# A change to a kernel

A Trainium2 kernel in raw Bass. Each change is traced through the code before it is run; then its result is given, and at the end why.

## The inputs

From the reference program:

~~~python
kernel_name = 'mk_vit_tower_d1_tok_img768_r4_30b605'
~~~

The reference program's inputs, by name, type and shape:

~~~text
x: float32 [64, 3, 128, 128]
L0_tok_Wq: float32 [64, 768, 192]
L0_tok_bq: float32 [64, 192]
L0_tok_Wk: float32 [64, 768, 192]
L0_tok_bk: float32 [64, 192]
L0_tok_Wv: float32 [64, 768, 192]
L0_tok_bv: float32 [64, 192]
L0_tok_ln_g: float32 [192]
L0_tok_ln_b: float32 [192]
L0_tok_p1_w: float32 [768, 192]
L0_tok_p1_b: float32 [192]
L0_tok_w0: float32 [192, 768]
L0_tok_b0: float32 [768]
L0_tok_w1: float32 [768, 768]
L0_tok_b1: float32 [768]
L0_tok_w2: float32 [768, 768]
L0_tok_b2: float32 [768]
L0_tok_w3: float32 [768, 768]
L0_tok_b3: float32 [768]
L0_tok_w4: float32 [768, 192]
L0_tok_b4: float32 [192]
L0_tok_p2_w: float32 [192, 192]
L0_tok_p2_b: float32 [192]
L0_attn_ln_in_g: float32 [192]
L0_attn_ln_in_b: float32 [192]
L0_attn_Wk: float32 [768, 192]
L0_attn_Wv: float32 [768, 192]
L0_attn_Wq: float32 [768, 192]
L0_attn_km_w1: float32 [48, 192]
L0_attn_km_b1: float32 [48]
L0_attn_km_w2: float32 [768, 48]
L0_attn_km_b2: float32 [768]
L0_attn_vm_w1: float32 [48, 192]
L0_attn_vm_b1: float32 [48]
L0_attn_vm_w2: float32 [768, 48]
L0_attn_vm_b2: float32 [768]
L0_attn_qm_w1: float32 [48, 192]
L0_attn_qm_b1: float32 [48]
L0_attn_qm_w2: float32 [768, 48]
L0_attn_qm_b2: float32 [768]
L0_attn_lnk_g: float32 [64]
L0_attn_lnk_b: float32 [64]
L0_attn_lnv_g: float32 [64]
L0_attn_lnv_b: float32 [64]
L0_attn_lnq_g: float32 [64]
L0_attn_lnq_b: float32 [64]
L0_attn_Wo: float32 [192, 768]
L0_attn_lr_scale: float32 [12]
L0_attn_Wg: float32 [192, 192]
L0_attn_bg: float32 [192]
L0_ffn_W1: float32 [128, 192]
L0_ffn_b1: float32 [128]
L0_ffn_W2: float32 [192, 128]
L0_ffn_b2: float32 [192]
L0_ffn_Wo: float32 [192, 192]
L0_ffn_bo: float32 [192]
L0_ffn_gamma: float32 [192]
L0_ffn_beta: float32 [192]
~~~

## The kernel

This version passes the check below. Parts that the changes do not touch are left out, as marked.

~~~python
import concourse.bass as bass
from concourse import mybir
from contextlib import ExitStack
F32 = mybir.dt.float32
F32R = mybir.dt.float32r
ALU = mybir.AluOpType
ACT = mybir.ActivationFunctionType
AX = mybir.AxisListType.X
P = 128
BATCH = 64
NPATCH = 64
INF = 768
CH = INF // P
ATT = 192
# ... lines 15 to 19 left out
HEADS = 12
# ... lines 21 to 24 left out
MOD = ATT // 4
R2 = ATT - P
AUG = R2 + MOD + 1
INNER = 128
BLK = 16
NBLK = P // BLK
SEQ = 64
BPS = SEQ // BLK
HH = HEADS // 2
BLK_PITCH = BLK * SEQ + BLK
HEAD_PITCH = NBLK * BLK_PITCH
EPS = 1e-5
NORM_AT = 500
MOD_PAIR = R2 + MOD
PIECE_BANK = (4, 7, 6, 0, 0, 1)
PIECE_NTH = (3, 1, 4, 2, 5, 6)
RAW_NTH = (2, 1, 4, 3, 5, 6)
PIECES = [(0, 512, 0), (512, 256, 0), (768, 256, 1), (1024, 512, 1), (1536, 512, 2), (2048, 256, 2)]
SIGNALS = """
# ... lines 44 to 48 left out
 att_bias_ready powers_set probs_zero prec_ready region_ready fold_ready fold_mm
 hp_in0 hp_in1 cstat_ready cvar_ready c1 c2 c3 c4 c5 crstd_ready x_ready xh_ready xT_mm xlin_copied xgate_copied
 mod_mm mod_ready gate_mm gate_ready xr_hi xr_ready
 piece_mm raw_ready sq_ready ssq_ready rs_var rs_ready kq_ready vs_ready
# ... lines 53 to 55 left out
 wo_mm hr_in0 hr_in1 gated_ready h2_ready tstat_ready tvar_ready t_eps t_rstd y2_ready h2b_ready
 y2T_mm y2T_ready f1_mm f1_ready f2_mm f2_ready fsq_ready f_eps f_rstd fg_ready res_ready out0 out1
# ... lines 58 to 77 left out
def build(nc, d, out):
    with ExitStack() as ctx:
        def sb(name, shape, dt=F32):
            return ctx.enter_context(nc.sbuf_tensor(name, shape, dt))
        S = {n: ctx.enter_context(nc.semaphore(n)) for n in SIGNALS}
        PS = ctx.enter_context(nc.psum_tensor("PS", [P, 8, 512], F32))
        n_dram = nc.dram_tensor("n_scratch", (HEADS * HEAD_PITCH,), F32, kind="Internal").ap()
        i_dram = nc.dram_tensor("i_scratch", (HEADS, NBLK, BLK, BLK), F32, kind="Internal").ap()
        h_dram = nc.dram_tensor("h_scratch", (BATCH, NPATCH, ATT), F32, kind="Internal").ap()
        cst = sb("cst", [P, 2 * P + 3 * SEQ + 2])
        ident = cst[:, 0:P]
        mask_n, mask_a, mask_e = [cst[:, P + i * SEQ:P + (i + 1) * SEQ] for i in range(3)]
        head_ones = cst[:, P + 3 * SEQ:P + 3 * SEQ + 2]
        same_head = cst[:, P + 3 * SEQ + 2:2 * P + 3 * SEQ + 2]
        vecs = sb("vecs", [P, 16])
        lnv_g, lnv_b, half_g, shift = [vecs[:, i:i + 1] for i in range(11, 15)]
        lnin_g1, lnin_g2, lnin_b1, lnin_b2 = [vecs[:, i:i + 1] for i in range(4)]
        lnk_g, lnk_b, lnq_g, lnq_b = [vecs[:, i:i + 1] for i in range(4, 8)]
        ffn_b1 = vecs[:, 8:9]
        att_bias = sb("att_bias", [HALF, 4])
        mod_bias = sb("mod_bias", [P, 2])
        tok_g = sb("tok_g", [P, ATT])
        gamma = sb("gamma", [P, ATT])
        beta = sb("beta", [P, ATT])
        ffn_bias = sb("ffn_bias", [P, ATT])
        ffn_b2 = sb("ffn_b2", [HALF, 2])
        ffn_b2w = sb("ffn_b2w", [HALF, 2, P])
        ffn_mean = sb("ffn_mean", [P, 4])
        lrs = sb("lrs", [P, HEADS + HH])
        lr = sb("lr", [P, HEADS + HH])
        beta_h = sb("beta_h", [P, HEADS + HH])
        spread = sb("spread", [P, P])
# ... lines 110 to 122 stand in the diff
        cw_hi = sb("cw_hi", [P, 2, ALL], F32R)
        cw_lo = sb("cw_lo", [P, 2, ALL], F32R)
        region = sb("region", [P, 31600])
        used = {"first": 0, "second": 0}
        def part(phase, parts, *dims):
            size = 1
            for n in dims:
                size *= n
            ap = region[0:parts, used[phase]:used[phase] + size]
            used[phase] += size
            assert used[phase] <= 31600, used
            if len(dims) == 2:
                ap = ap.rearrange("p (a b) -> p a b", a=dims[0])
            if len(dims) == 3:
                ap = ap.rearrange("p (a b c) -> p a b c", a=dims[0], b=dims[1])
            if len(dims) == 4:
                ap = ap.rearrange("p (a b c e) -> p a b c e", a=dims[0], b=dims[1], c=dims[2])
            return ap
        wt = [part("first", P, 2, 3, CH, ATT) for _ in range(2)]
        xt = [part("first", P, CH, P) for _ in range(2)]
        qk_bias = [part("first", HALF, 2, 4) for _ in range(2)]
        bv = [part("first", P, ATT) for _ in range(2)]
        qk = part("first", P, 2 * ATT)
        v = [part("first", P, ATT) for _ in range(2)]
        qkT = part("first", HALF, 4, P)
        rmax = part("first", P, 1)
# ... lines 149 to 172 left out
        chain_b = sb("chain_b", [P, 3, HC])
        p2a = sb("p2a", [HALF, ATT])
        p2b = sb("p2b", [HALF + 1, ATT])
        b4r = sb("b4r", [HALF + 1, ATT])
        powers = sb("powers", [P, 6, GROUPS])
        cw = chain_w[1].rearrange("p a b -> p (a b)").rearrange("p (k n) -> p k n", k=2)
        cw_sum = sb("cw_sum", [P, 2, GROUPS])
        cw_mean = sb("cw_mean", [P, 2, GROUPS])
# ... lines 181 to 187 left out
        x_aug = part("second", P, 4, P)
        xg1 = part("second", P, P)
        xg2 = part("second", R2 + 1, P)
        gate = [part("second", P, ATT) for _ in range(4)]
        raw = part("second", P, ALL)
        sq = part("second", P, ALL)
        ssq = part("second", P, GROUPS)
        rs_var = part("second", P, GROUPS)
        rs = part("second", P, GROUPS)
        kq = part("second", P, 2 * KD)
        vs = [part("second", P, KD) for _ in range(2)]
        kqT = part("second", P, HH, 2, P)
        ksq = part("second", P, HH, P)
        norm = part("second", P, 6, HEADS)
        rhs = [part("second", P, KD) for _ in range(2)]
        nscale = part("second", P, HEADS, SEQ)
        nmat = [part("second", P, HEADS, SEQ) for _ in range(2)]
        amat = [part("second", P, HEADS, SEQ) for _ in range(2)]
        dT = part("second", P, HEADS, SEQ)
        blocks = part("second", NBLK * HEADS, BLK, BLK)
        inv = part("second", NBLK * HEADS, BLK, BLK)
        prod = part("second", NBLK * HEADS, 512)
        mid = part("second", NBLK * HEADS, 64)
        eT = part("second", P, HEADS, SEQ)
        y, c1, z, c = [part("second", P, KD) for _ in range(4)]
        outT = part("second", P, HH, P)
        gated = part("second", P, ATT)
        h2 = part("second", P, ATT)
        h2b = part("second", P, ATT)
        tstat = part("second", P, 6)
        tvar = part("second", P, 2)
# ... lines 219 to 225 stand in the diff
        fg = part("second", P, ATT)
        res = [part("second", P, ATT) for _ in range(2)]
        xr_hi, xr_lo = [[sb(f"{name}{i}", [P, 4, P], F32R) for i in range(2)] for name in ("xr_hi", "xr_lo")]
        block = ctx.enter_context(nc.Block())
        def settled(engine):
            engine.nop(nofuse=True)
        def need(engine, signal, count):
            if count > 0:
                engine.wait_ge(S[signal], count)
        def upto(n, per=1, part=None):
            return min(per * n + (per if part is None else part), per * TILES)
        def live(n):
            return 0 <= n < TILES
        @block.sync
        def _(sp):
            small = [(cst[:, :], d["consts"]), (vecs[:, 0:9], d["vecs"]), (vecs[0:R2, 9:11], d["vecs2"]),
                     (att_bias[:, :], d["att_bias"]), (mod_bias[0:MOD_PAIR, :], d["mod_bias"]),
                     (tok_g[:, :], d["tok_g"].to_broadcast([P, ATT])), (gamma[:, :], d["gamma"].to_broadcast([P, ATT])),
                     (beta[:, :], d["beta"].to_broadcast([P, ATT])), (ffn_bias[:, :], d["bo"].to_broadcast([P, ATT])),
                     (ffn_b2[:, :], d["ffn_b2"]), (vecs[:, 11:13], d["lnv"]), (lrs[:, HEADS:], d["lr_pairs"]),
                     (lrs[:, 0:HEADS], d["lr_scale"].to_broadcast([P, HEADS])),
                     (chain_b[:, :, :], d["chain_b"]), (p2a[:, :], d["p2"][0:HALF]), (p2b[:, :], d["p2"][HALF:ATT + 1]),
                     (b4r[HALF:HALF + 1, :], d["b4"]), (ffn_w2[:, :, :], d["ffn_w2"]), (ffn_wo[:, :, :], d["ffn_wo"]),
                     (p1w[:, :, :], d["p1_w"])]
            for g in range(3):
                pair = slice(2 * g, 2 * g + 2)
# ... lines 252 to 254 left out
            for dst, src in small:
                sp.dma_start(dst, src).then_inc(S["par_in"], 16)
# ... lines 257 to 262 left out
                    sp.dma_start(bv[t.par][e * 64:e * 64 + 64, :], d["bv"][t.n, e].to_broadcast([64, ATT]))\
                      .then_inc(S[f"bias_in{t.par}"], 16)
            def load_pair(t):
                for j, (name, used_by) in enumerate((("Wq", "qk_mm"), ("Wk", "qk_mm"), ("Wv", "v_mm"))):
                    if t.after(2) and j != 1:
                        sp.wait_ge(S[used_by], t.n - 1)
                        settled(sp)
                    sp.dma_start(wt[t.par][:, :, j, :, :], d[name].rearrange("m e p c a -> m p e c a")[t.n])\
                      .then_inc(S[f"wx_in{t.par}"], 16)
                if t.after(2):
                    sp.wait_ge(S["qkv_done"], t.n - 1)
                    settled(sp)
                sp.dma_start(xt[t.par][:, :, :], d["x"][t.n]).then_inc(S[f"wx_in{t.par}"], 16)
            def store_h(t):
                sp.wait_ge(S["h_ready"], t.n + 1)
                settled(sp)
                for e in range(2):
                    sp.dma_start(h_dram.rearrange("b (m e) f -> m e b f", e=2)[t.n, e], hb[t.par][e * 64:e * 64 + 64, :])\
                      .then_inc(S[f"h_out{t.par}"], 16)
            load_pair(Step(0, 0))
            load_biases(Step(0, 0))
            sp.dma_start(chain_w4[:, :, :], d["w4"]).then_inc(S["last_in"], 16)
            sp.wait_ge(S["bt_copied"], 1)
            settled(sp)
            sp.dma_start(chain_w[0][:, :, :], d["w3"]).then_inc(S["chain_in2"], 16)
            load_pair(Step(0, 1))
# ... lines 289 to 297 stand in the diff
                if t.inside(PAIRS):
                    load_pair(t)
                t = Step(it, u, 1)
                if t.inside(PAIRS):
                    load_biases(t)
                c2 = Step(it, u, 4)
                if c2.after(0):
                    store_h(c2)
            step_b(1, 0)
            step_b(1, 1)
            with sp.Fori(2, PAIRS // 2) as it:
                step_b(it, 0)
                step_b(it, 1)
            for s in range(PAIRS, PAIRS + 4):
                step_b(s // 2, s % 2)
            sp.wait_ge(S["h_out0"], PAIRS // 2 * 32)
            sp.wait_ge(S["h_out1"], PAIRS // 2 * 32)
            settled(sp)
            h_tiles = h_dram.rearrange("(t e) n f -> t (e n) f", e=2)
            out_tiles = out.rearrange("(t e) n f -> t (e n) f", e=2)
            def load_h(dst, signal, n):
                sp.dma_start(dst[n % 2][:, :], h_tiles[n]).then_inc(S[f"{signal}{n % 2}"], 16)
            def store_result(m):
                sp.wait_ge(S["res_ready"], m + 1)
                settled(sp)
                sp.dma_start(out_tiles[m], res[m % 2][:, :]).then_inc(S[f"out{m % 2}"], 16)
            def scatter_inverse(k):
# ... lines 325 to 327 left out
                sp.dma_start(i_dram.rearrange("h b c t -> (h b) c t"), inv[:, :, :]).then_inc(S["inv_stored"], 16)
# ... lines 329 to 331 left out
                for b in range(NBLK):
                    at = b % BPS * BLK
                    sp.dma_start(dT[b * BLK:b * BLK + BLK, :, at:at + BLK],
                                 i_dram[:, b].rearrange("h c t -> c h t")).then_inc(S["scatter_done"], 16)
            def gather_blocks(j):
# ... lines 337 to 339 left out
                for e in range(2):
                    rows = bass.AP(n_dram.tensor, e * BPS * BLK_PITCH, [[SEQ, SEQ], [HEAD_PITCH, HEADS], [1, SEQ]])
                    sp.dma_start(rows, nmat[j % 2][64 * e:64 * e + 64, :, :]).then_inc(S["n_stored"], 16)
# ... lines 343 to 369 left out
        def _(pe):
            def mm(dst, lhsT, rhs, first=True, last=True):
                return nc.tensor.matmul(dst, lhsT, rhs, start=first, stop=last)
# ... lines 373 to 482 left out
                    if a.after(1):
                        pe.wait_ge(S["attn_ready"], a.n)
                    mm(PS[:, 6, 0:ATT], probsT[:, :], v[a.par][:, :]).then_inc(S["attn_mm"], 1)
            for s in range(2):
                step_b(s // 2, s % 2)
            with pe.Fori(1, PAIRS // 2) as it:
                step_b(it, 0)
                step_b(it, 1)
            for s in range(PAIRS, PAIRS + 2):
                step_b(s // 2, s % 2)
            pe.wait_ge(S["cw_ready"], 2)
            pe.wait_ge(S["zexp_ready"], PAIRS)
            pe.wait_ge(S["attn_ready"], PAIRS)
            def spread_shift():
                pe.wait_ge(S["fold_ready"], 3)
                pe.wait_ge(S["cw_in"], 160)
                for i in range(HH):
                    last = mm(PS[:, (2, 3, 5)[i // 2], i % 2 * ATT:(i % 2 + 1) * ATT], spread[:, :], wo[:, i, :])
                last.then_inc(S["fold_mm"], 1)
            def turn_x(x):
                pe.wait_ge(S["xh_ready"], x + 1)
                need(pe, "outT_ready", upto(x - 4, 2))
                for k, src in enumerate((xh, xn)):
                    nc.tensor.transpose(PS[:, 1, 2 * k * P:2 * k * P + P], src[:, 0:P], ident)
                    last = nc.tensor.transpose(PS[0:R2, 1, 2 * k * P + P:2 * k * P + 2 * P], src[:, P:ATT], ident)
                last.then_inc(S["xT_mm"], 1)
# ... lines 509 to 519 stand in the diff
                pe.wait_ge(S["xgate_copied"], 2 * x + 2)
                need(pe, "at_ready", upto(x - 2, 4))
                need(pe, "n_ready", upto(x - 2, 4))
                need(pe, "raw_ready", upto(x - 1, 6, RAW_NTH[0]))
                mm(PS[:, 4, 0:ATT], xg1[:, :], gate_a[:, :], True, False)
                mm(PS[:, 4, 0:ATT], xg2[:, :], gate_b[:, :], False, True).then_inc(S["gate_mm"], 1)
            def project(t, pieces):
                for i in pieces:
                    col, width, m = PIECES[i]
                    if i == 1:
                        pe.wait_ge(S["xr_ready"], t + 1)
                        pe.wait_ge(S["mod_ready"], 3 * t + 3)
                    if i == 3:
                        need(pe, "c_ready", upto(t - 3, 2))
                    if i == 0:
                        need(pe, "kqT_ready", upto(t - 1, 4))
                        need(pe, "gate_ready", t + 1)
                    if i == 2:
                        need(pe, "norm_copied", upto(t - 1, 2))
                    if i == 4:
                        pe.wait_ge(S["raw_ready"], 6 * t + RAW_NTH[3])
                    if i == 5:
                        need(pe, "outT_ready", upto(t - 3, 2))
                        pe.wait_ge(S["xlin_copied"], upto(t + 1, 2))
                        pe.wait_ge(S["xgate_copied"], upto(t + 1, 2))
                    dst = PS[:, PIECE_BANK[i], 0:width]
                    n = 0
                    for k, parts in ((0, P), (1, AUG)):
                        for xs, ws in ((xr_hi[t % 2], cw_hi), (xr_hi[t % 2], cw_lo), (xr_lo[t % 2], cw_hi)):
                            slot = 0 if k == 0 else 1 + m
                            last = mm(dst, xs[0:parts, slot, :], ws[0:parts, k, col:col + width], n == 0, n == 5)
                            n += 1
                    last.then_inc(S["piece_mm"], 1)
            def turn_kq(j):
# ... lines 554 to 558 left out
                need(pe, "z_ready", upto(j - 2, 2))
                need(pe, "gate_ready", upto(j + 1))
# ... lines 561 to 565 left out
            def key_norms(j):
                pe.wait_ge(S["ksq_ready"], j + 1)
                need(pe, "f1_ready", upto(j - 3))
                settled(pe)
                for i in range(HH):
                    for e in range(2):
                        tokens = slice(64 * e, 64 * e + 64)
                        for odd, bank in enumerate((6, 3)):
                            rows = slice(64 * odd, 64 * odd + 64)
                            last = mm(PS[tokens, bank, NORM_AT + i:NORM_AT + i + 1], ksq[rows, i, tokens], head_ones[rows, odd:odd + 1])
                last.then_inc(S["norm_mm"], 1)
            def grams(j, half):
                if half == 0:
                    pe.wait_ge(S["kqT_ready"], 4 * j + 4)
                    pe.wait_ge(S["norm_copied"], 2 * j + 2)
                    need(pe, "raw_ready", upto(j + 1, 6, RAW_NTH[0]))
                    need(pe, "outT_ready", upto(j - 2, 2))
                settled(pe)
                for i in (range(4), range(4, 6))[half]:
                    for odd, e, first, count in ((0, 0, 0, 2), (1, 1, 0, 1), (0, 1, 0, 2), (1, 0, 0, 1), (1, 1, 1, 1), (1, 0, 1, 1)):
                        rows = slice(64 * odd, 64 * odd + 64)
                        cols = slice(64 * e, 64 * e + 64)
                        to = 64 * (1 - e if first else e)
                        at = i % 4 * P + first * SEQ
                        last = mm(PS[to:to + 64, 2 + 2 * odd + half, at:at + count * SEQ], kqT[rows, i, 0, cols],
                                  kqT[rows, i, first:first + count, cols])
                last.then_inc(S["ga_mm"], 1)
            def across(dst, lhsT, rhs, stop):
                settled(pe)
                for h in range(HEADS):
                    for e in range(2):
                        rows = slice(64 * e, 64 * e + 64)
                        to = 64 * (1 - e if h % 2 else e)
                        done = nc.tensor.matmul(dst(slice(to, to + 64), h), lhsT[rows, h, :], rhs(rows, h),
                                                start=h < 2, stop=stop, skip_group_check=True)
                return done
            def along(odd, dst, rhs, start, stop):
                settled(pe)
                for h in range(odd, HEADS, 2):
                    for r in range(2):
                        rows = slice(64 * r, 64 * r + 64)
                        done = nc.tensor.matmul(dst(rows, h), eT[rows, h, :], rhs(rows, h),
                                                start=start and h == odd, stop=stop, skip_group_check=True)
                return done
            def by_parity(banks):
                return lambda rows, h: PS[rows, banks[h % 2], h // 2 * HD:(h // 2 + 1) * HD]
            in_f, in_a, in_z = by_parity((0, 1)), by_parity((0, 1)), by_parity((5, 2))
            def cols_of(src):
                return lambda rows, h: src[rows, h * HD:(h + 1) * HD]
            def form_e(k):
                pe.wait_ge(S["scatter_done"], (k + 1) * NBLK * 16)
                pe.wait_ge(S["n_ready"], 4 * k + 4)
                need(pe, "raw_ready", upto(k + 2, 6))
                need(pe, "outT_ready", upto(k - 1, 2))
                across(in_f, nmat[k % 2], lambda rows, h: dT[rows, h, :], True).then_inc(S["f_mm"], 1)
            def start_y(k):
                pe.wait_ge(S["rscale_ready"], k + 1)
                pe.wait_ge(S["et_ready"], 2 * k + 2)
                across(in_a, dT, cols_of(rhs[k % 2]), False).then_inc(S["y_mm"], 1)
# ... lines 625 to 627 left out
            def second_order(k, i):
                pe.wait_ge(S["c1_ready"], 2 * k + i + 1)
                if i == 0:
                    need(pe, "at_ready", upto(k + 1, 4))
                    need(pe, "n_ready", upto(k + 1, 4))
                    need(pe, "f2_ready", upto(k - 2))
# ... lines 634 to 637 left out
            def read_out(k):
                pe.wait_ge(S["c_ready"], 2 * k + 2)
                need(pe, "f2_ready", upto(k - 2))
                settled(pe)
                for h in range(HEADS):
                    odd = h % 2
                    for e in range(2):
                        r = 1 - e if odd else e
                        rows = slice(64 * r, 64 * r + 64)
                        dst = PS[64 * odd:64 * odd + 64, (1, 5)[e], h // 2 * SEQ:(h // 2 + 1) * SEQ]
                        last = mm(dst, c[rows, h * HD:(h + 1) * HD], amat[k % 2][rows, h, :])
                last.then_inc(S["out_mm"], 1)
            def weigh_out(l):
                pe.wait_ge(S["outT_ready"], 2 * l + 2)
                need(pe, "raw_ready", upto(l + 3, 6, RAW_NTH[1]))
# ... lines 653 to 655 left out
            def turn_y2(l):
                pe.wait_ge(S["y2_ready"], l + 1)
                need(pe, "norm_copied", upto(l + 2, 2))
                need(pe, "raw_ready", upto(l + 3, 6, RAW_NTH[2]))
                nc.tensor.transpose(PS[:, 6, 0:P], y2[:, 0:P], ident)
                nc.tensor.transpose(PS[0:R2, 6, P:2 * P], y2[:, P:ATT], ident).then_inc(S["y2T_mm"], 1)
            def ffn_first(l):
                pe.wait_ge(S["y2T_ready"], 2 * l + 2)
                mm(PS[:, 6, 2 * P:3 * P], ffn1a[:, :], y2T1[:, :], True, False)
                mm(PS[:, 6, 2 * P:3 * P], ffn1b[:, :], y2T2[:, :], False, True).then_inc(S["f1_mm"], 1)
            def ffn_second(m):
                pe.wait_ge(S["f1_ready"], m + 1)
                need(pe, "at_ready", upto(m + 3, 4))
                need(pe, "n_ready", upto(m + 3, 4))
                need(pe, "outT_ready", upto(m + 1, 2))
# ... lines 671 to 719 left out
        def _(act):
# ... lines 721 to 723 left out
            def step_b(it, u):
                t, a, c2 = Step(it, u), Step(it, u, 1), Step(it, u, 2)
                if t.inside(PAIRS):
# ... lines 727 to 729 left out
                    act.activation(qk[:, :], PS[:, 0, 0:2 * ATT], ACT.Copy).then_inc(S["qk_copied"], 1)
# ... lines 731 to 739 left out
                if a.inside(PAIRS):
                    act.wait_ge(S["nmax_ready"], a.n + 1)
                    if a.after(1):
                        act.wait_ge(S["pt_mm"], a.n)
                        act.wait_ge(S["prec_ready"], a.n)
                    else:
                        act.wait_ge(S["probs_zero"], 1)
                    for e in range(2):
                        rows = slice(64 * e, 64 * e + 64)
                        act.activation(probs[rows, rows], PS[rows, 4, 0:64], ACT.Exp, bias=nmax[rows, :], scale=scale,
                                       accum_out=prob_sum[rows, :]).then_inc(S["expP_ready"], 1)
                if c2.inside(PAIRS):
                    act.wait_ge(S["zneg_ready"], c2.n + 1)
                    if c2.after(1):
                        act.wait_ge(S["h_ready"], c2.n)
                    act.activation(zexp[:, :], PS[:, 7, 2 * P:2 * P + ATT], ACT.Exp, bias=zneg[:, :], accum_out=zsum[:, :])\
                       .then_inc(S["zexp_ready"], 1)
                if a.inside(PAIRS):
                    act.wait_ge(S["pt_mm"], a.n + 1)
                    if a.after(1):
                        act.wait_ge(S["attn_mm"], a.n)
                    act.activation(probsT[:, :], PS[:, 5, 0:P], ACT.Copy).then_inc(S["pt_copied"], 1)
                if t.inside(PAIRS):
                    act.wait_ge(S["qkv_done"], t.n + 1)
                    if t.after(2):
# ... lines 765 to 771 stand in the diff
                for e in range(2):
                    act.activation(outT[:, :, e * SEQ:(e + 1) * SEQ],
                                   PS[:, (1, 5)[e], 0:HH * SEQ].rearrange("p (a b) -> p a b", a=HH), ACT.Copy)\
                       .then_inc(S["outT_ready"], 1)
            def affine_kq(j):
                need(act, "ga_mm", 2 * j)
                need(act, "ksq_ready", j)
                for i, (m, pairs, bank, at) in enumerate(((0, slice(0, 4), 2, 0), (1, slice(0, 4), 4, 0),
                                                          (0, slice(4, 6), 3, 0), (1, slice(4, 6), 3, 2 * P))):
                    n = pairs.stop - pairs.start
                    act.wait_ge(S["kqT_mm"], 3 * j + min(i + 1, 3))
                    act.activation(kqT[:, pairs, m, :], PS[:, bank, at:at + n * P].rearrange("p (a b) -> p a b", a=n), ACT.Identity,
                                   scale=(lnk_g, lnq_g)[m], bias=(lnk_b, lnq_b)[m]).then_inc(S["kqT_ready"], 1)
            def key_squares(j):
                act.wait_ge(S["kqT_ready"], 4 * j + 4)
                need(act, "norm_mm", j)
                act.activation(ksq[:, :, :], kqT[:, :, 0, :], ACT.Square).then_inc(S["ksq_ready"], 1)
            def take_piece(t, i):
                col, width, m = PIECES[i]
                act.wait_ge(S["piece_mm"], 6 * t + PIECE_NTH[i])
                if i == 1:
                    need(act, "kq_ready", 2 * t - 1)
                    need(act, "sq_ready", 3 * t - 2)
                if i == 3:
                    need(act, "kq_ready", 2 * t)
                    need(act, "sq_ready", 3 * t - 1)
# ... lines 798 to 800 left out
                act.activation(raw[:, col:col + width], PS[:, PIECE_BANK[i], 0:width], ACT.Copy).then_inc(S["raw_ready"], 1)
            def squares(t, m):
                act.wait_ge(S["raw_ready"], 6 * t + 2 * m + 2)
                need(act, "ssq_ready", 3 * (t - 1) + m + 1)
                act.activation(sq[:, m * KD:(m + 1) * KD], raw[:, m * KD:(m + 1) * KD], ACT.Square, scale=HD ** -0.5).then_inc(S["sq_ready"], 1)
            def copy_x(x):
# ... lines 807 to 809 left out
                act.activation(x_aug[:, 0, :], PS[:, 1, 0:P], ACT.Identity, scale=lnin_g1, bias=lnin_b1).then_inc(S["xlin_copied"], 1)
                act.activation(x_aug[0:R2, 1:4, :], PS[0:R2, 1, P:2 * P].unsqueeze(1).to_broadcast([R2, 3, P]), ACT.Identity,
                               scale=vecs[0:R2, 9:10], bias=vecs[0:R2, 10:11]).then_inc(S["xlin_copied"], 1)
                act.activation(xg1[:, :], PS[:, 1, 2 * P:3 * P], ACT.Copy).then_inc(S["xgate_copied"], 1)
                act.activation(xg2[0:R2, :], PS[0:R2, 1, 3 * P:4 * P], ACT.Copy).then_inc(S["xgate_copied"], 1)
            def gelu(x):
                act.wait_ge(S["mod_mm"], x + 1)
                rows = slice(R2, R2 + MOD)
                for m, (at, i) in enumerate(((slice(0, MOD), 0), (rows, 0), (rows, 1))):
                    act.activation(x_aug[rows, 1 + m, :], PS[at, 7, i * P:(i + 1) * P], ACT.Gelu,
                                   bias=mod_bias[at, i:i + 1]).then_inc(S["mod_ready"], 1)
            def odd_heads(buf, i):
                return buf.rearrange("p (g o d) -> p g o d", o=2, d=HD)[:, :, i, :]
            def in_bank(bank):
                return PS[:, bank, 0:HH * HD].rearrange("p (g d) -> p g d", d=HD)
            def take_y(k, i):
                act.wait_ge(S["y_mm"], k + 1)
                need(act, "a1_mm", 2 * k)
                act.activation(odd_heads(y, i), in_bank((0, 1)[i]), ACT.Copy).then_inc(S["y_ready"], 1)
            def take_c1(k, i):
                act.wait_ge(S["a1_mm"], 2 * k + i + 1)
                need(act, "z_mm", 2 * k)
                act.activation(odd_heads(c1, i), in_bank((0, 1)[i]), ACT.Copy).then_inc(S["c1_ready"], 1)
            def take_z(k, i):
                act.wait_ge(S["z_mm"], 2 * k + i + 1)
                need(act, "a2_mm", 2 * k)
                act.activation(odd_heads(z, i), in_bank((5, 2)[i]), ACT.Copy).then_inc(S["z_ready"], 1)
            def take_c(k, i):
                act.wait_ge(S["a2_mm"], 2 * k + i + 1)
                need(act, "out_mm", k)
                act.activation(odd_heads(c, i), in_bank((0, 1)[i]), ACT.Copy).then_inc(S["c_ready"], 1)
            def copy_y2(l):
# ... lines 842 to 848 stand in the diff
                act.activation(f1[:, :], PS[:, 6, 2 * P:3 * P], ACT.Relu, bias=ffn_b1).then_inc(S["f1_ready"], 1)
            def high_part(x):
                act.wait_ge(S["mod_ready"], 3 * x + 3)
                act.wait_ge(S["xlin_copied"], 2 * x + 2)
                need(act, "piece_mm", 6 * (x - 1))
                need(act, "xr_ready", x - 1)
                act.activation(xr_hi[x % 2][:, :, :], x_aug[:, :, :], ACT.Copy).then_inc(S["xr_hi"], 1)
            def scale_v(j):
                act.wait_ge(S["rs_ready"], 3 * j + 3)
                act.wait_ge(S["raw_ready"], 6 * j + 6)
                need(act, "rscale_ready", j - 1)
                for h in range(HEADS):
                    last = act.activation(vs[j % 2][:, h * HD:(h + 1) * HD], raw[:, 2 * KD + h * HD:2 * KD + (h + 1) * HD], ACT.Copy,
                                          scale=rs[:, 2 * HEADS + h:2 * HEADS + h + 1])
                last.then_inc(S["vs_ready"], 1)
            def open_gate(x):
                act.wait_ge(S["gate_mm"], x + 1)
                need(act, "gated_ready", x - 3)
                act.activation(gate[x % 4][:, :], PS[:, 4, 0:ATT], ACT.Tanh, scale=0.5).then_inc(S["gate_ready"], 1)
            def mean_square(l):
                act.wait_ge(S["f2_ready"], l + 1)
                need(act, "f_eps", l)
                act.activation(fsq[:, :], f2[:, :], ACT.Square, scale=float(ATT) ** -0.5, accum_out=tr[:, 2:3])\
                   .then_inc(S["fsq_ready"], 1)
            for s in range(TILES + 5):
                x, t, j, k, l, m = s, s - 1, s - 2, s - 3, s - 4, s - 5
# ... lines 875 to 910 left out
                    take_c1(k, 0)
                    take_c1(k, 1)
                    take_z(k, 0)
                    take_z(k, 1)
                if live(l):
                    relu(l)
                if live(k):
                    take_c(k, 0)
                    take_c(k, 1)
        @block.gpsimd
        def _(pool):
            for i, value in enumerate((-0.5, 0.5, -1.0, EPS, 1.0 / HD, 1e-6)):
                pool.memset(powers[:, i, :], value).then_inc(S["powers_set"], 1)
            pool.memset(probs[:, :], 0.0).then_inc(S["probs_zero"], 1)
            pool.wait_ge(S["probs_zero"], 1)
            pool.memset(attT2[HALF:HALF + 1, :], 1.0).then_inc(S["ones_set"], 1)
            pool.wait_ge(S["powers_set"], 6)
            pool.wait_ge(S["ones_set"], 1)
            root, square_root, inverse, eps, per_head, tiny = [powers[:, i, :] for i in range(6)]
            def step_b(it, u):
                c2 = Step(it, u, 2)
                if c2.inside(PAIRS):
                    pool.wait_ge(S["bvar_ready"], c2.n + 1)
                    pool.tensor_tensor(bvare[:, :], bvar[:, 1:2], eps[:, 0:1], ALU.add).then_inc(S["bvareps_ready"], 1)
                    pool.wait_ge(S["bvareps_ready"], c2.n + 1)
                    pool.tensor_tensor(brstd[:, :], bvare[:, :], root[:, 0:1], ALU.pow).then_inc(S["brstd_ready"], 1)
# ... lines 937 to 943 stand in the diff
            def input_rstds(x):
                r = rstd_parts
                pool.wait_ge(S["cvar_ready"], x + 1)
                pool.tensor_tensor(r[:, 0:1], cvar[:, 1:2], eps[:, 0:1], ALU.add).then_inc(S["c1"], 1)
                pool.wait_ge(S["c1"], x + 1)
                need(pool, "x_ready", x)
                pool.tensor_tensor(r[:, 1:2], r[:, 0:1], root[:, 0:1], ALU.pow).then_inc(S["c2"], 1)
                pool.wait_ge(S["c2"], x + 1)
                pool.tensor_tensor(r[:, 2:3], r[:, 1:2], r[:, 1:2], ALU.mult).then_inc(S["c3"], 1)
                pool.wait_ge(S["c3"], x + 1)
                pool.tensor_tensor(r[:, 3:4], r[:, 2:3], cvar[:, 1:2], ALU.mult).then_inc(S["c4"], 1)
                pool.wait_ge(S["c4"], x + 1)
                pool.tensor_tensor(r[:, 4:5], r[:, 3:4], eps[:, 0:1], ALU.add).then_inc(S["c5"], 1)
                pool.wait_ge(S["c5"], x + 1)
                need(pool, "xh_ready", x)
                pool.tensor_tensor(r[:, 5:6], r[:, 4:5], root[:, 0:1], ALU.pow).then_inc(S["crstd_ready"], 1)
            def output_rstd(m):
                pool.wait_ge(S["fsq_ready"], m + 1)
                pool.tensor_tensor(tr[:, 3:4], tr[:, 2:3], eps[:, 0:1], ALU.add).then_inc(S["f_eps"], 1)
                pool.wait_ge(S["f_eps"], m + 1)
                need(pool, "fg_ready", m)
                pool.tensor_tensor(tr[:, 4:5], tr[:, 3:4], root[:, 0:1], ALU.pow).then_inc(S["f_rstd"], 1)
            def residual_rstd(l):
                pool.wait_ge(S["tvar_ready"], l + 1)
                pool.tensor_tensor(tr[:, 0:1], tvar[:, 1:2], eps[:, 0:1], ALU.add).then_inc(S["t_eps"], 1)
                pool.wait_ge(S["t_eps"], l + 1)
# ... lines 970 to 984 left out
            def head_rstds(t, m):
                cols = slice(m * HEADS, (m + 1) * HEADS)
                pool.wait_ge(S["ssq_ready"], 3 * t + m + 1)
                pool.tensor_tensor(rs_var[:, cols], ssq[:, cols], eps[:, cols], ALU.add).then_inc(S["rs_var"], 1)
# ... lines 989 to 993 left out
                pool.tensor_tensor(rs[:, cols], rs_var[:, cols], root[:, cols], ALU.pow).then_inc(S["rs_ready"], 1)
# ... lines 995 to 1013 left out
        def _(dve):
# ... lines 1015 to 1029 left out
            for k in range(3):
                dve.wait_ge(S["bt_mm"], k + 1)
                dst = bt[(k + 1) % 2].rearrange("p (a b) n -> p a b n", b=2)
                src = PS[:, 0:3, 0:2 * (ATT + 1)].rearrange("p a (b n) -> p a b n", b=2)
                dve.tensor_copy(dst, src).then_inc(S["bt_copied"], 1)
# ... lines 1035 to 1047 left out
            for i, wide in enumerate((ffn2, ffn_bias)):
# ... lines 1049 to 1052 left out
            for i, wide in enumerate((ffn2, ffn_bias)):
                dve.tensor_scalar(wide[:, :], wide[:, :], ffn_mean[:, 2 + i:3 + i], None, ALU.subtract).then_inc(S["ffn_ready"], 1)
            def centre_weights(k):
                parts = (P, AUG)[k]
                group = cw[0:parts, k, :].rearrange("p (g d) -> p g d", d=HD)
                if k == 0:
                    dve.wait_ge(S["cw_in"], 160)
                    dve.tensor_scalar(cw[R2:AUG, 1, :], cw[R2:AUG, 1, :], 0.1, None, ALU.mult).then_inc(S["cw_step"], 1)
# ... lines 1061 to 1067 left out
            def split_weights(k):
                parts = (P, AUG)[k]
                dve.wait_ge(S["cw_step"], 4 * k + 4)
                dve.tensor_copy(cw_hi[0:parts, k, :], cw[0:parts, k, :]).then_inc(S["cw_step"], 1)
                dve.wait_ge(S["cw_step"], 4 * k + 5)
                dve.tensor_tensor(cw_lo[0:parts, k, :], cw[0:parts, k, :], cw_hi[0:parts, k, :].bitcast(F32), ALU.subtract)\
# ... lines 1074 to 1138 left out
            dve.wait_ge(S["region_ready"], 5)
# ... lines 1140 to 1151 left out
            def invert_small(k):
                dve.wait_ge(S["gather_done"], (k + 1) * 16)
                need(dve, "inv_stored", k * 16)
                for r in range(1, 4):
# ... lines 1156 to 1158 left out
                    dve.tensor_tensor(diag(prod, 0, (r * r, 4), (r, r), (1, r)), diag(inv, 0, (step, 4), (BLK, r), (1, r)),
                                      diag(blocks, r * BLK, (step, 4), (0, r), (1, r)), ALU.mult).then_inc(S["sub_mul"], 1)
                    dve.wait_ge(S["sub_mul"], 7 * k + r)
                    dve.tensor_reduce(diag(inv, r, (step, 4), (BLK, r)), diag(prod, 0, (r * r, 4), (r, r), (1, r)), AX, ALU.add)\
                       .then_inc(S["sub_step"], 1)
            def join(k, size, done):
# ... lines 1165 to 1170 left out
                for p in range(pairs):
                    last = dve.tensor_tensor(diag(prod, p * plane * size, *cube),
                                             diag(blocks, p * step + low, (0, size), (BLK, size), (1, size)),
                                             diag(inv, p * step, (BLK, size), (0, size), (1, size)), ALU.mult)
# ... lines 1175 to 1179 left out
                for p in range(pairs):
                    last = dve.tensor_tensor(diag(prod, p * plane * size, *cube),
                                             diag(mid, p * plane, (size, size), (0, size), (1, size)),
                                             diag(inv, p * step + low + size, (0, size), (1, size), (BLK, size)), ALU.mult)
                last.then_inc(S["sub_mul"], 1)
                dve.wait_ge(S["sub_mul"], 7 * k + done + 2)
                for p in range(pairs):
                    last = dve.tensor_reduce(diag(inv, p * step + size, (BLK, size), (1, size)),
# ... lines 1188 to 1210 left out
            def gate_out(l):
                dve.wait_ge(S["wo_mm"], l + 1)
                dve.wait_ge(S["gate_ready"], l + 1)
                dve.scalar_tensor_tensor(out=gated[:, :], in0=gate[l % 4][:, :], scalar=1.0, in1=PS[:, 7, 0:ATT],
                                         op0=ALU.add, op1=ALU.mult).then_inc(S["gated_ready"], 1)
            def add_residual(l):
                dve.wait_ge(S["gated_ready"], l + 1)
# ... lines 1218 to 1234 left out
            def heads_of(odd, half):
                return slice(8 * half + odd, 8 * half + odd + (7, 3)[half], 2)
# ... lines 1237 to 1250 left out
            def take_norm(j):
                dve.wait_ge(S["norm_mm"], j + 1)
                need(dve, "n1", j)
                for odd, bank in enumerate((6, 3)):
# ... lines 1255 to 1291 left out
            def low_part(x):
                dve.wait_ge(S["xr_hi"], x + 1)
                need(dve, "piece_mm", 6 * (x - 1))
                dve.tensor_tensor(xr_lo[x % 2][:, :, :], x_aug[:, :, :], xr_hi[x % 2][:, :, :].bitcast(F32), ALU.subtract).then_inc(S["xr_ready"], 1)
# ... lines 1296 to 1357 left out
def host_layout(i):
    import numpy as np
    a = {k.replace("L0_", ""): np.asarray(v) for k, v in i.items()}
    row = lambda x: x.reshape(1, -1)
    flat = a["x"].reshape(BATCH, 3, 8, 16, 8, 16).transpose(0, 2, 4, 1, 3, 5).reshape(BATCH, NPATCH, INF)
    d = {}
    d["x"] = flat.transpose(1, 2, 0).reshape(PAIRS, 2, P, CH, BATCH).transpose(0, 2, 3, 1, 4).reshape(PAIRS, P, CH, P)
    for w in ("Wq", "Wk", "Wv"):
        d[w] = a["tok_" + w].reshape(PAIRS, 2, P, CH, ATT)
    halves = lambda b: b.reshape(PAIRS, 2, 2, HALF)
    d["bqk"] = np.concatenate([halves(a["tok_bq"]), halves(a["tok_bk"])], axis=2).transpose(0, 3, 1, 2)
    d["bv"] = a["tok_bv"].reshape(PAIRS, 2, 1, ATT)
    d["p1_w"] = a["tok_p1_w"].reshape(P, CH, ATT)
    chunked = lambda w: w.reshape(HC, P, -1).transpose(1, 0, 2)
    d["w0T"] = chunked(np.concatenate([a["tok_w0"].T, a["tok_b0"].reshape(-1, 1)], axis=1))
    for w in ("w1", "w2", "w3", "w4"):
        d[w] = chunked(a["tok_" + w])
    d["chain_b"] = np.stack([a["tok_" + b].reshape(HC, P).T for b in ("b1", "b2", "b3")], axis=1)
    d["p2"] = np.concatenate([a["tok_p2_w"], row(a["tok_p2_b"])])
    d["b4"] = row(a["tok_b4"])
    d["att_bias"] = np.concatenate([a["tok_ln_b"].reshape(2, HALF).T, a["tok_p1_b"].reshape(2, HALF).T], axis=1)
    d["tok_g"] = row(a["tok_ln_g"])
    twice = lambda b: np.concatenate([b, b])
    d["vecs"] = np.stack([a["attn_ln_in_g"][0:P], a["attn_ln_in_g"][0:P], a["attn_ln_in_b"][0:P], a["attn_ln_in_b"][0:P],
                          twice(a["attn_lnk_g"]), twice(a["attn_lnk_b"]), twice(a["attn_lnq_g"]), twice(a["attn_lnq_b"]),
                          a["ffn_b1"]], axis=1)
    d["vecs2"] = np.stack([a["attn_ln_in_g"][P:], a["attn_ln_in_b"][P:]], axis=1)
    gap = np.zeros(R2 - MOD, np.float32)
# ... lines 1386 to 1392 stand in the diff
    d["WoT"] = a["attn_Wo"].T.reshape(HEADS // 2, P, ATT).transpose(1, 0, 2)
# ... lines 1394 to 1400 stand in the diff
    d["bo"], d["gamma"], d["beta"] = row(a["ffn_bo"]), row(a["ffn_gamma"]), row(a["ffn_beta"])
    n = np.arange(P)
    m = np.arange(SEQ)
    row = (n % SEQ)[:, None]
    below, above = row > m[None, :], row < m[None, :]
    outside = row // BLK != m[None, :] // BLK
    heads = n[:, None] // HD == np.arange(2)[None, :]
    same = n[:, None] // HD == n[None, :] // HD
    d["consts"] = np.concatenate([np.eye(P), -1.0 * below, above, above & outside, heads, same], axis=1).astype(np.float32)
    return {k: np.ascontiguousarray(v) for k, v in d.items()}
def kernel(**inputs):
    import numpy as np
    import concourse.bacc as bacc
    from concourse.bass_utils import run_bass_kernel_spmd as run
    nc = bacc.Bacc("TRN2", target_bir_lowering=False, num_devices=1)
    arrays = {"in_" + k: v for k, v in host_layout(inputs).items()}
    d = {k[3:]: nc.dram_tensor(k, v.shape, mybir.dt.from_np(v.dtype), kind="ExternalInput").ap() for k, v in arrays.items()}
    out = nc.dram_tensor("out", (BATCH, NPATCH, ATT), F32, kind="ExternalOutput").ap()
    build(nc, d, out)
    return run(nc, [arrays], core_ids=[0]).results[0]["out"]
~~~

## The check

Each version is built for the chip and then run in the instruction-level simulator with its race detector on. The run must end, and the outputs must be finite and agree with the reference within bounds. A version can fail by a data race, a semaphore race, a deadlock, NaN or inf, wrong values, a read of memory that it has not written, or a refusal by the build. The simulator fills memory that was never written with NaN and refuses most reads of bytes that still belong to an earlier tile.

## Change 1, to the kernel above

~~~diff
--- before.py
+++ after.py
@@ -110,13 +110,13 @@
         p1w = sb("p1w", [P, CH, ATT])
         weff1 = sb("weff1", [HALF, ATT])
         weff2 = sb("weff2", [HALF + 1, ATT])
-        mod1a = sb("mod1a", [P, MOD_PAIR + MOD])
-        mod1b = sb("mod1b", [R2, MOD_PAIR + MOD])
+        mod1a = sb("mod1a", [P, 2 * MOD_PAIR])
+        mod1b = sb("mod1b", [P, 2 * MOD_PAIR])
         gate_a = sb("gate_a", [P, ATT])
         gate_b = sb("gate_b", [R2 + 1, ATT])
         wo = sb("wo", [P, HEADS // 2, ATT])
         ffn1a = sb("ffn1a", [P, INNER])
-        ffn1b = sb("ffn1b", [R2, INNER])
+        ffn1b = sb("ffn1b", [P, INNER])
         ffn_w2 = sb("ffn_w2", [HALF, 2, INNER])
         ffn_wo = sb("ffn_wo", [HALF, 2, ATT])
         ffn2 = sb("ffn2", [INNER, ATT])
@@ -219,7 +219,7 @@
         tr = part("second", P, 5)
         y2 = part("second", P, ATT)
         y2T1 = part("second", P, P)
-        y2T2 = part("second", R2, P)
+        y2T2 = part("second", P, P)
         f1 = part("second", P, P)
         f2 = part("second", P, ATT)
         fsq = part("second", P, ATT)
@@ -289,9 +289,9 @@
             sp.wait_ge(S["bt_copied"], 2)
             settled(sp)
             for dst, src in [(cw[:, 0, :], d["kqvT"][0:P]), (cw[0:R2, 1, :], d["kqvT"][P:ATT]),
-                             (cw[R2:AUG, 1, :], d["modT"]), (mod1a[:, :], d["mod1T"][0:P]), (mod1b[:, :], d["mod1T"][P:ATT]),
+                             (cw[R2:AUG, 1, :], d["modT"]), (mod1a[:, :], d["mod1T"][0:P]), (mod1b[:, :], d["mod1T"][P:2 * P]),
                              (gate_a[:, :], d["gateT"][0:P]), (gate_b[:, :], d["gateT"][P:ATT + 1]), (wo[:, :, :], d["WoT"]),
-                             (ffn1a[:, :], d["ffn1T"][0:P]), (ffn1b[:, :], d["ffn1T"][P:ATT])]:
+                             (ffn1a[:, :], d["ffn1T"][0:P]), (ffn1b[:, :], d["ffn1T"][P:2 * P])]:
                 sp.dma_start(dst, src).then_inc(S["cw_in"], 16)
             def step_b(it, u):
                 t = Step(it, u)
@@ -509,11 +509,12 @@
             def modifier(x):
                 pe.wait_ge(S["xlin_copied"], 2 * x + 2)
                 pe.wait_ge(S["xgate_copied"], 2 * x + 2)
-                need(pe, "gated_ready", upto(x - 4))
-                for part, (w, rows) in enumerate(((mod1a, P), (mod1b, R2))):
-                    for i, (first, cols) in enumerate(((0, slice(0, MOD_PAIR)), (R2, slice(MOD_PAIR, MOD_PAIR + MOD)))):
-                        last = nc.tensor.matmul(PS[first:MOD_PAIR, 7, i * P:(i + 1) * P], w[:, cols],
-                                                x_aug[0:rows, part, :], start=part == 0 and i == 0, stop=part == 1,
+                need(pe, "mod_ready", 3 * x)
+                need(pe, "raw_ready", upto(x - 1, 6, RAW_NTH[4]))
+                for part, w in enumerate((mod1a, mod1b)):
+                    for i in range(2):
+                        last = nc.tensor.matmul(PS[0:MOD_PAIR, 7, i * P:(i + 1) * P], w[:, i * MOD_PAIR:(i + 1) * MOD_PAIR],
+                                                x_aug[:, part, :], start=part == 0 and i == 0, stop=part == 1,
                                                 skip_group_check=True)
                 last.then_inc(S["mod_mm"], 1)
             def gates(x):
@@ -765,7 +766,7 @@
                         act.wait_ge(S["attn_mm"], t.n - 1)
                     act.activation(v[t.par][:, :], PS[:, 1 + t.par, 0:ATT], ACT.Copy).then_inc(S["v_copied"], 1)
             pipeline(act, PAIRS, 2, step_b)
-            act.wait_ge(S["region_ready"], 5)
+            act.wait_ge(S["region_ready"], 6)
             def turned_out(l):
                 act.wait_ge(S["out_mm"], l + 1)
                 need(act, "wo_mm", l)
@@ -842,7 +843,7 @@
                 act.wait_ge(S["y2T_mm"], l + 1)
                 need(act, "f1_mm", l)
                 act.activation(y2T1[:, :], PS[:, 6, 0:P], ACT.Copy).then_inc(S["y2T_ready"], 1)
-                act.activation(y2T2[:, :], PS[0:R2, 6, P:2 * P], ACT.Copy).then_inc(S["y2T_ready"], 1)
+                act.activation(y2T2[0:R2, :], PS[0:R2, 6, P:2 * P], ACT.Copy).then_inc(S["y2T_ready"], 1)
             def relu(l):
                 act.wait_ge(S["f1_mm"], l + 1)
                 need(act, "f2_mm", l)
@@ -937,7 +938,7 @@
             pipeline(pool, PAIRS, 2, step_b)
             pool.wait_ge(S["h_out0"], PAIRS // 2 * 32)
             pool.wait_ge(S["h_out1"], PAIRS // 2 * 32)
-            for i, (dst, value) in enumerate(((x_aug, 1.0), (xg2, 1.0), (dT, 0.0), (inv, 0.0))):
+            for i, (dst, value) in enumerate(((x_aug, 1.0), (xg2, 1.0), (y2T2, 0.0), (dT, 0.0), (inv, 0.0))):
                 pool.memset(dst, value).then_inc(S["region_ready"], 1)
                 pool.wait_ge(S["region_ready"], i + 1)
             pool.memset(inv.rearrange("p a b -> p (a b)")[:, 0:BLK * BLK:BLK + 1], 1.0).then_inc(S["region_ready"], 1)
@@ -1386,7 +1387,9 @@
     pairs = [np.concatenate([a["attn_km_b1"], gap, a["attn_qm_b1"]]), np.concatenate([np.zeros(R2, np.float32), a["attn_vm_b1"]])]
     d["mod_bias"] = np.stack(pairs, axis=1)
     k1, q1, v1 = [a[f"attn_{m}m_w1"].T for m in "kqv"]
-    d["mod1T"] = np.concatenate([k1, np.zeros((ATT, R2 - MOD), np.float32), q1, v1], axis=1)
+    gap = lambda n: np.zeros((ATT, n), np.float32)
+    tall = lambda w: np.concatenate([w, np.zeros((2 * P - ATT, w.shape[1]), np.float32)])
+    d["mod1T"] = tall(np.concatenate([k1, gap(R2 - MOD), q1, gap(R2), v1], axis=1))
     d["modT"] = np.concatenate([np.concatenate([a[f"attn_{m}m_w2"].T, row(a[f"attn_{m}m_b2"])]) for m in "kqv"], axis=1)
     d["kqvT"] = np.concatenate([a["attn_Wk"].T, a["attn_Wq"].T, a["attn_Wv"].T], axis=1)
     d["gateT"] = np.concatenate([a["attn_Wg"].T, row(a["attn_bg"])])
@@ -1394,7 +1397,7 @@
     d["lnv"] = np.stack([twice(a["attn_lnv_g"]), twice(a["attn_lnv_b"])], axis=1)
     d["lr_scale"] = row(a["attn_lr_scale"])
     d["lr_pairs"] = np.repeat(a["attn_lr_scale"].reshape(HH, 2).T, HD, axis=0)
-    d["ffn1T"] = a["ffn_W1"].T
+    d["ffn1T"] = tall(a["ffn_W1"].T)
     d["ffn_w2"] = a["ffn_W2"].reshape(2, HALF, INNER).transpose(1, 0, 2)
     d["ffn_wo"] = a["ffn_Wo"].T.reshape(2, HALF, ATT).transpose(1, 0, 2)
     d["ffn_b2"] = a["ffn_b2"].reshape(2, HALF).T
~~~

### Trace

1. The hunks, in order.
- `mod1a` goes from [P, 160] to [P, 224], `mod1b` from [64, 160] to [P, 224], and `ffn1b` from [64, 128] to [P, 128].
- `y2T2` goes from 64 to 128 partitions of the second-phase region.
- The loads of `mod1b` and `ffn1b` take DRAM rows P:2P.
- `modifier` drops the `gated_ready` wait, adds waits on `mod_ready` and `raw_ready`, contracts over 128 rows and writes PS[0:112, 7] twice.
- ACT waits for `region_ready` 6.
- `copy_y2` writes `y2T2[0:R2]`.
- Pool adds a memset of `y2T2`.
- The host pads `mod1T` to 256x224 and `ffn1T` to 256x128.

2. Shapes. MOD = 48, R2 = 64, MOD_PAIR = 112, AUG = 113. The columns of `mod1T` are k1 48, gap 16, q1 48 (112 so far), then gap 64, v1 48, which makes 224 = 2 * MOD_PAIR. `tall` adds 64 zero rows to 192, giving 256. Rows P:2P are therefore 64 real rows and 64 zero rows, and they fill all 128 partitions of `mod1b`. The same holds for `ffn1b`. `gap` is rebound only after `pairs` was evaluated with the old array. The DMA list still has ten entries, so `cw_in` still ends at 160.

3. Matmul results. For i = 0 the output rows are k at 0:48 and q at 64:112. For i = 1 v sits at 64:112. `gelu` reads exactly `(slice(0, MOD), 0), (rows, 0), (rows, 1)`. The first matmul has start on rows 0:112, which touches all four quadrants. By the Trainium skill's PSUM page, start clears the written-bits of the whole bank on the quadrants written, so the i = 1, part 0 matmul without start overwrites and both part 1 matmuls accumulate. Previously i = 1 wrote only 64:112; the wider write adds nothing that is read.

4. Do the zero weight rows meet NaN? `x_aug[:, 1, :]` rows 0:64 come from `copy_x`. Rows 64:112 hold 1.0 from the memset when x = 0, and the previous `gelu` afterwards. Rows 112:128 keep 1.0. All are finite, and the weights there are 0. For `y2T2`, rows 64:128 are the new memset 0.0 and rows 0:64 are written by ACT. Without that memset they would be bytes of the first phase; with it they are clean.

5. Modifier now reads rows 64:112 of slot 1, which `gelu` writes. At x = 0 there is no wait and the memset value is read. At x = 1 `need(pe, "mod_ready", 3 * x)` asks for 3, all three increments of `gelu(0)`; at x = 5 it asks for 15, through `gelu(4)`. In the other direction `gelu(x)` has `act.wait_ge(S["mod_mm"], x + 1)`. Both sides are closed.

6. Region signal. There are now five looped memsets plus the diagonal one, so the total is 6. ACT waits for 6. DVE still has `dve.wait_ge(S["region_ready"], 5)`. Can DVE touch `inv` before its diagonal is 1.0? After 5, the zero memset of `inv` is complete, and only the diagonal is open. The printed DVE use of `inv` begins in `invert_small(0)` with `dve.wait_ge(S["gather_done"], (k + 1) * 16)`. The gather moves blocks of N, formed from `grams`, which waits `kqT_ready`; that is incremented by ACT after its wait for 6. So the diagonal memset precedes the first read by a chain of semaphores. Other early DVE work on inputs does not name `inv`. The scatter into `dT` follows the inverse, and `dT` is memset fourth.

7. The increments of `region_ready` are serialised by `pool.wait_ge(S["region_ready"], i + 1)`, so the value 5 has one meaning: the first five memsets. No ambiguous wait arises.

8. First read of `x_aug` by PE: modifier waits `xlin_copied` 2x + 2, and ACT increments it after `region_ready` 6. The memset reaches PE by that chain. `y2T2` reaches `ffn_first` by `y2T_ready` 2l + 2, also from ACT.

9. Bank 7. Its printed users are the first-phase `zexp` read, piece 1 (256 columns), modifier and `gelu`, and the output product that `gate_out` reads as `PS[:, 7, 0:ATT]`. The old wait asked for x - 3 gated results: at x = 4, `gated_ready` 1. The base did not hang, so with x = s and l = s - 4 PE issues `weigh_out(l)` before `modifier(x)`. Does anything still order DVE's read of bank 7 before modifier's write?

10. New wait: `upto(x - 1, 6, RAW_NTH[4])` = 6(x - 1) + 5; x = 0 gives -1 (skipped), x = 1 gives 5, x = 5 gives 29. Piece 1 of tile x - 1 is raw number 1, so this covers ACT's read of piece 1. It does not name `gate_out` itself.

11. Paths that can carry `gate_out(l)` to PE: `turn_y2(l)` waits `y2_ready` l + 1, downstream of `gated_ready`; `open_gate(x)` has `need(act, "gated_ready", x - 3)`, the same count as the removed wait, so any later ACT increment in that step (such as the piece 4 copy, if it follows) carries it; `xh_ready` x + 1 feeds `turn_x` and so `xlin_copied`, if DVE runs `gate_out(l)` earlier. Which of these stands before modifier depends on the step orders of PE, ACT and DVE, which are left out. No printed line proves the edge missing, and none proves it present.

12. Could the new raw wait hang? It needs piece 4 of tile x - 1 issued earlier on PE. Piece 1 of tile t waits only `mod_ready` 3t + 3, so `modifier(t + 1)` must come after piece 1 of t in the passing order, else bank 7 would be overwritten before `gelu`. That places modifier behind at least the start of the projection. Whether it is behind piece 4 is in the omitted order. ACT's `take_piece` waits only on earlier kq, sq and piece counts in the printed lines, so the copy itself does not wait on modifier of x.

13. Next write of bank 7: piece 1 of tile x waits `mod_ready` 3x + 3, after `gelu(x)`; `weigh_out` waits raw 1 of tile l + 3. These are unchanged.

14. Space: `mod1a` and `mod1b` add 256 bytes each per partition and `ffn1b` adds none, since a narrow tensor already reserves its bytes on all partitions. `y2T2` keeps its 128 columns. Growth is 512 bytes; the total cannot be formed from the printed lines.

15. Weighing. Shapes, padding, memset and the `region_ready` count close. The riskiest access is modifier's write into bank 7 beside `gate_out`, where the direct wait was removed; a race there is the chief alternative, with a hang on the piece 4 wait second. The remaining routes, `open_gate`'s `need(act, "gated_ready", x - 3)` and `turn_y2`'s `y2_ready`, can carry the order. For the new operand reads the closing line is `need(pe, "mod_ready", 3 * x)`. The forecast is a pass, with real doubt over bank 7.

Verdict before the run: it passes the check (chance of passing: 63 in 100).

### Result

The version failed with a data race.

~~~text
PsumBankConflict: PSUM bank conflict (core 0): PE WRITE(PS) and the earlier DVE READ(PS) both use PSUM bank 7, partitions 0-31, and nothing orders them: the earlier instruction is DVE instruction #597 and engine PE is only synchronized with DVE instructions through #595.
Prior Instruction I-18697 : DVE TensorScalarPtr wait:S[gate_ready]>=1 out=[dt.float32@region_set+24708:[[31600, 128], [1, 192]]] in=[dt.float32@region_set+1936:[[31600, 128], [1, 192]], 1, dt.float32@PS_set+3584:[[4096, 128], [1, 192]]] op0=AluOpType.add reverse0=False op1=AluOpType.mult reverse1=False apply_transpose=False is_tensor_scalar_addr=False is_scalar_tensor_tensor=True is_tensor_tensor_scan=False negate_second_output=False  update:S[gated_ready]++1
Current Instruction I-2413 :  PE Matmult wait:S[raw_ready]>=23 out=[dt.float32@PS_set+3584:[[4096, 112], [1, 128]]] in=[dt.float32@region_set+1168:[[31600, 128], [1, 128]], dt.float32@mod1a_set:[[224, 128], [1, 112]]] start_tensor_calc=True stop_tensor_calc=False tile_size=(128, 128) tile_position=(0, 0) 
~~~

## Trying a fix

The message sets a PE matmul that writes bank 7 against an earlier DVE read, #597, while PE is ordered only through DVE #595. The PE wait `raw_ready>=23` is 6(x - 1) + 5 at x = 4, so it is `modifier(4)`. The read carries `gate_ready>=1` and adds `gated_ready`, so it is `gate_out(0)` reading `PS[:, 7, 0:ATT]`. The change removed `need(pe, "gated_ready", upto(x - 4))`, which asks for exactly 1 at x = 4. The new raw wait counts ACT copies and does not cover #597; the possible routes of step 11 did not carry it. A repair must hold the first write of bank 7 until `gate_out(x - 4)` completes. Restoring the wait in `modifier` does that directly, and both new waits stay.

~~~diff
--- before.py
+++ after.py
@@ -510,4 +510,5 @@
                 pe.wait_ge(S["xlin_copied"], 2 * x + 2)
                 pe.wait_ge(S["xgate_copied"], 2 * x + 2)
+                need(pe, "gated_ready", upto(x - 4))
                 need(pe, "mod_ready", 3 * x)
                 need(pe, "raw_ready", upto(x - 1, 6, RAW_NTH[4]))
~~~

The restored count is x - 3, which includes `gate_out(x - 4)`, so the DVE read completes before PE writes bank 7. The passing kernel had this same wait here, so by itself it should not hang. The remaining risk is a second fault behind this one, such as the changed `region_ready` counts or another user of bank 7 in left-out lines. The run already reached x = 4 with the new raw wait, which makes a hang there unlikely. Chance of passing: 87 in 100.

The patched version passed the check.

The run confirms that the restored wait orders the bank 7 accesses and that no hang or wrong value follows in the simulator; the patched version was not run on a chip. It cures the fault and takes back one removed line. The wider operands stay. No run shows that the two kept waits are needed: for `mod_ready`, piece 1 of x - 1 already asks for 3x, likely earlier on PE.

## Why change 1 failed

A PE write to a PSUM bank must be ordered after another engine's earlier read of the same bank and quadrant. The removed `gated_ready` wait gave that: `gate_out` raises the count itself.

A chip can be harmed (not run): the Trainium skill's PSUM page says a TensorE write meeting a VectorE read in one bank and quadrant raises `PSUM_COLLISION` and can spoil the read. Columns may also be overwritten before they are read.

The trace in hindsight. Step 15 went wrong, resting on step 11. Steps 9 and 10 had the pair, the removed count and the fact that the new wait "does not name `gate_out` itself"; the forecast then let possible routes "carry the order".

The routes were not tested against the wait put in. `open_gate(4)` does ask `gated_ready` 1, but it first needs `gate_mm` 5. Piece 4 of tile 3 needs no such thing: piece 0 asks `gate_ready` 4, so `open_gate(3)`, whose `gated_ready` count is 0. Piece 4 itself asks only `raw_ready` 6t + 3. So on this route only ACT's own order could make count 23 imply `gated_ready` 1, by placing `open_gate(4)` before the copy of piece 4. Those lines are left out, but the report, with PE ordered only through DVE #595, shows that it did not. `turn_y2` was credited without any printed line putting it before `modifier`. `xh_ready` 5 does stand before `modifier(4)`, through `turn_x` and `xlin_copied`, but it helps only if DVE runs `gate_out(0)` first, and the race report rules that out. The "closing line" `mod_ready` was right for the operand reads that step 15 named, but it says nothing of `gate_out`'s read of the bank.

The hang weighed in step 12 did not occur: the patched version keeps the piece 4 wait and ran to its end. Step 12 was also wrong that piece 1 waits only `mod_ready`: it waits `xr_ready` t + 1 too, which does not bear on this race.

To carry over. When a change swaps the wait before a write to a shared PSUM bank, list each earlier reader of that bank on another engine and require a wait chain that starts at that read's own increment or at a later one of the same engine that is ordered after the read. A wait on a third engine's count serves only if the counted increment is itself ordered after the read.
